# A change to a kernel

A Trainium2 kernel in raw Bass. Each change is traced through the code before it is run; then its result is given, and at the end why.

## The inputs

The reference program's inputs, by name, type and shape:

~~~text
x: float32 [4, 512, 128]
ctx_1024: float32 [4, 77, 128]
L0_attn_Wq: float32 [128, 128]
L0_attn_Wk: float32 [128, 128]
L0_attn_Wv: float32 [128, 128]
L0_attn_Wo: float32 [128, 128]
L0_xattn_Wq: float32 [128, 128]
L0_xattn_bq: float32 [128]
L0_xattn_Wk: float32 [128, 128]
L0_xattn_bk: float32 [128]
L0_xattn_Wv: float32 [128, 128]
L0_xattn_bv: float32 [128]
L0_xattn_Wo: float32 [128, 128]
L0_xattn_bo: float32 [128]
L0_ffn_gate_w: float32 [8, 128]
L0_ffn_w1: float32 [8, 128, 256]
L0_ffn_w2: float32 [8, 256, 128]
L0_ffn_w3: float32 [8, 128, 256]
L1_attn_Wq: float32 [128, 128]
L1_attn_Wk: float32 [128, 128]
L1_attn_Wv: float32 [128, 128]
L1_attn_Wo: float32 [128, 128]
L1_attn_bo: float32 [128]
L1_attn_proj: float32 [16, 32, 8]
L1_xattn_ln_gamma: float32 [128]
L1_xattn_ln_beta: float32 [128]
L1_xattn_w_q: float32 [128, 1024]
L1_xattn_w_kv: float32 [128, 2048]
L1_xattn_w_out: float32 [1024, 128]
L1_xattn_b_out: float32 [128]
L1_xattn_gate: float32 [1]
L1_ffn_scores: float32 [512, 8]
L1_ffn_expert_weights: float32 [512, 2]
L1_ffn_expert_indices: int32 [512, 2]
L1_ffn_w1: float32 [8, 128, 512]
L1_ffn_w2: float32 [8, 512, 128]
L1_ffn_bias: float32 [128]
L2_attn_Wq: float32 [1024, 128]
L2_attn_Wk: float32 [1024, 128]
L2_attn_Wv: float32 [1024, 128]
L2_attn_pre_proj: float32 [16, 16]
L2_attn_post_proj: float32 [16, 16]
L2_attn_mem_k: float32 [16, 64, 64]
L2_attn_mem_v: float32 [16, 64, 64]
L2_attn_Wout: float32 [128, 1024]
L2_attn_bout: float32 [128]
L2_xattn_w_q: float32 [128, 128]
L2_xattn_b_q: float32 [128]
L2_xattn_w_k: float32 [128, 128]
L2_xattn_b_k: float32 [128]
L2_xattn_w_v: float32 [128, 128]
L2_xattn_b_v: float32 [128]
L2_xattn_w_o: float32 [128, 128]
L2_xattn_b_o: float32 [128]
L2_ffn_wr: float32 [128, 8]
L2_ffn_br: float32 [8]
L2_ffn_w1: float32 [8, 128, 512]
L2_ffn_b1: float32 [8, 512]
L2_ffn_w2: float32 [8, 512, 128]
L2_ffn_b2: float32 [8, 128]
L3_attn_Wq: float32 [128, 128]
L3_attn_bq: float32 [128]
L3_attn_Wk: float32 [128, 128]
L3_attn_bk: float32 [128]
L3_attn_Wv: float32 [128, 128]
L3_attn_bv: float32 [128]
L3_attn_Wo: float32 [128, 128]
L3_attn_bo: float32 [128]
L3_attn_prior_lambda: float32 []
L3_xattn_Wq: float32 [128, 128]
L3_xattn_Wk: float32 [128, 128]
L3_xattn_Wv: float32 [128, 128]
L3_xattn_Wo: float32 [128, 128]
L3_xattn_bo: float32 [128]
L3_ffn_router_w: float32 [8, 128]
L3_ffn_experts_bias: float32 [8]
L3_ffn_w1: float32 [8, 128, 256]
L3_ffn_w3: float32 [8, 128, 256]
L3_ffn_w2: float32 [8, 256, 128]
L3_ffn_sw1: float32 [1, 128, 256]
L3_ffn_sw3: float32 [1, 128, 256]
L3_ffn_sw2: float32 [1, 256, 128]
~~~

## The kernel

This version passes the check below. Parts that the changes do not touch are left out, as marked.

~~~python
from contextlib import ExitStack
import numpy as np
import concourse.bass as bass
from concourse import mybir
F32 = mybir.dt.float32
I32 = mybir.dt.int32
ALU = mybir.AluOpType
ACT = mybir.ActivationFunctionType
AX = mybir.AxisListType.X
P = 128
D = 128
B = 4
S = 512
NT = S // P
NH = 16
SC = 77
E = 8
BANK = 512
# ... lines 19 to 21 left out
def columns(*pieces):
    at, out = 0, {}
# ... lines 24 to 43 left out
ROWS, NROWS = columns(("zero", D), ("x0_bv", D), ("x0_bo", D), ("a1_bo", D), ("x1_bo", D), ("f1_b", D), ("a2_bo", D),
# ... lines 45 to 48 left out
    def row(self, name, at=0, n=None):
# ... lines 50 to 62 left out
class Step:
# ... lines 64 to 72 left out
    def sb(self, name, shape, dt=F32):
        return self.ctx.enter_context(self.nc.sbuf_tensor(f"{name}_{self.index}", shape, dt))
    def ps(self, name, shape):
        return self.ctx.enter_context(self.nc.psum_tensor(f"{name}_{self.index}", shape, F32))
    def sem(self, name):
        s = self.ctx.enter_context(self.nc.semaphore(f"{name}_{self.index}", num=FIRST_SEM + len(self.sems)))
# ... lines 79 to 84 left out
def begin(core, index, step):
    nc = core.nc
    with nc.Block() as block:
        @block.sync
        def _(sp):
            k = core.order.index(index)
            if k + 1 < len(core.order):
                nxt = core.order[k + 1]
                sp.dma_start(core.arena[nxt % 2][:, 0:WIDTHS[nxt]], core.packed[nxt]).then_inc(core.arrived[nxt % 2], 16)
            sp.wait_ge(core.arrived[index % 2], 16 * (k // 2 + 1))
class Norm:
    def __init__(self, st, affine=False):
        self.st, self.affine = st, affine
# ... lines 98 to 146 left out
    def scalar(self, act, bank):
        act.wait_ge(self.turned, 1)
        act.activation(self.xnT[:], bank[:, 0:S], ACT.Copy).then_inc(self.xnT_ready, 1)
def normalise_first(core, name):
    with ExitStack() as ctx:
        st = Step(core, ctx, name, {})
        norm = Norm(st)
        done = st.sem("dve_done")
        with core.nc.Block() as block:
            @block.vector
            def _(dve):
                chain = Chain(dve, done)
                norm.statistics(dve, chain, core.X[:, 0])
                norm.normalise(dve, chain, core.X[:, 0])
            @block.gpsimd
            def _(pool):
                norm.gpsimd(pool)
        st.end_pass()
def self_attention(core, index, pieces, rows, rope):
    nc = core.nc
    dh = 8
# ... lines 168 to 172 left out
    with ExitStack() as ctx:
        st = Step(core, ctx, index, pieces)
        norm = Norm(st)
        QT, KT, VT = st.sb("QT", [P, S]), st.sb("KT", [P, S]), st.sb("VT", [P, S])
# ... lines 177 to 186 left out
        O, OT = st.sb("O", [P, NT, D]), st.sb("OT", [P, S])
        ps_s = st.ps("ps_s", [P, 3, BANK])
        ps_t = st.ps("ps_t", [P, 3, BANK])
        ps_o = st.ps("ps_o", [P, BANK])
# ... lines 191 to 196 left out
        o_ready, o_turned, oT_ready, out_made, v_turned, v_ready = (st.sem(n) for n in (
# ... lines 198 to 202 left out
        else:
            addend_v = addend
            with nc.Block() as block:
                @block.vector
                def _(dve):
                    gauss = st.piece("gauss").rearrange("p (t s) -> p t s", t=NT)
                    for t in range(NT):
                        dve.tensor_scalar(addend[:, t, :], gauss[:, t, :], st.piece("lam"), -1.0, ALU.mult, ALU.mult)
        def kept(engine, u):
            engine.wait_ge(kept_v if u % 2 else kept_a, u // 2 + 1)
        with nc.Fori(0, B) as b:
            with nc.Block() as block:
                @block.gpsimd
                def _(pool):
                    norm.gpsimd(pool)
                @block.tensor
                def _(pe):
                    norm.tensor(pe, ps_m)
                    pe.wait_ge(norm.xnT_ready, 1)
                    for name, bank in (("wk", ps_s[:, 1, :]), ("wq", ps_s[:, 0, :]), ("wv", ps_s[:, 2, :])):
                        pe.matmul(bank, st.piece(name), norm.xnT[:], start=True, stop=True).then_inc(qkv_made, 1)
# ... lines 224 to 265 left out
                    pe.wait_ge(oT_ready, 1)
# ... lines 267 to 271 left out
                def _(act):
                    norm.scalar(act, ps_m)
                    dest = (raw[:, 0, :], raw[:, 1, :]) if rope else (QT[:], KT[:])
                    for n, i in enumerate((1, 0)):
                        act.wait_ge(qkv_made, n + 1)
                        act.activation(dest[i], ps_s[:, i, :], ACT.Identity, bias=st.piece(("bq", "bk")[i])).then_inc(qkv_kept, 1)
                    act.wait_ge(qkv_made, 3)
                    act.activation(VT[:], ps_s[:, 2, :], ACT.Identity, bias=st.piece("bv")).then_inc(qkv_kept, 1)
                    for step in range(NU + KEEP):
                        u = step
                        if u < NU:
                            h, t = divmod(u, NT)
                            act.wait_ge(shifted, u + 1)
                            if u >= NPR:
                                act.wait_ge(turned, u - NPR + 1)
                            act.activation(pr[:, u % NPR, 0:width[t]], sc[:, u % NSC, 0:width[t]], ACT.Exp,
                                           bias=low[:, u:u + 1], scale=-1.0, accum_out=den[:, h, t:t + 1]).then_inc(exped, 1)
                        u = step - KEEP
                        if u >= 0 and u % 2 == 0:
                            act.wait_ge(turned, u + 1)
                            if u >= NPT:
                                act.wait_ge(weighted, u - NPT + 1)
                            n = width[u % NT]
                            act.activation(PTs[:, u % NPT, 0:n], ps_t[:, u % 3, 0:n], ACT.Copy).then_inc(kept_a, 1)
                    act.wait_ge(o_turned, 1)
                    act.activation(OT[:], ps_m[:], ACT.Copy).then_inc(oT_ready, 1)
                @block.vector
                def _(dve):
                    chain = Chain(dve, dve_done)
                    if rope:
# ... lines 302 to 307 left out
                        chain.done(dve.tensor_tensor(KT[:], KT[:], rot[:, 1, :], ALU.add))
                        dve.tensor_tensor(QT[:], QT[:], rot[:, 0, :], ALU.add).then_inc(keys_ready, 1)
# ... lines 310 to 312 left out
                    def mask_keys(h):
                        dve.tensor_scalar(KM[:, h, :], KT[:], core.const("head8")[:, h:h + 1], -scale, ALU.mult,
# ... lines 315 to 347 left out
                    pv = ps_o[:].rearrange("p (t h d) -> p t h d", t=NT, h=NH)
                    for t in range(NT):
                        dve.tensor_tensor(ov[:, t], pv[:, t], rden[:, :, t].unsqueeze(2).to_broadcast([P, NH, dh]),
# ... lines 351 to 355 left out
def cross_attention(core, index, pieces, rows, dh):
    nc = core.nc
    NJ = NH * dh // P
    scale = float(dh) ** -0.5
    wide = dh == 64
    G = 4
    head_mask = "head64" if wide else "head8"
    with ExitStack() as ctx:
        st = Step(core, ctx, index, pieces)
        norm = Norm(st, affine=wide)
        cT = st.sb("cT", [P, SC])
        QT = st.sb("QT", [P, NJ, S])
        KM = st.sb("KM", [P, NH, SC])
        V = st.sb("V", [SC, NJ * P])
# ... lines 370 to 373 left out
        O, OT = st.sb("O", [P, 2, NJ * P]), st.sb("OT", [P, 2, NJ, P])
# ... lines 375 to 377 left out
        ps_o = st.ps("ps_o", [P, 2, BANK])
        dve_done = st.sem("dve_done")
        ctx_ready, q_made, q_kept, k_made, k_kept, v_made, v_kept = (st.sem(n) for n in (
            "ctx_ready", "q_made", "q_kept", "k_made", "k_kept", "v_made", "v_kept"))
        scored, shifted, exped, summed, turned, kept = (st.sem(n) for n in (
            "scored", "shifted", "exped", "summed", "turned", "kept"))
        weighted, o_ready, o_turned, oT_ready, out_made, added = (st.sem(n) for n in (
            "weighted", "o_ready", "o_turned", "oT_ready", "out_made", "added"))
        ident = core.const("ident")
        begin(core, index, st)
        if wide:
            with nc.Block() as block:
                @block.scalar
                def _(act):
                    act.activation(gate[:], st.piece("gate"), ACT.Tanh)
        def weight(name, j):
            c, _ = pieces[name]
            return st.w[:, c + j * P:c + (j + 1) * P]
        NO = max(1, NJ // 4)
        with nc.Fori(0, B) as b:
            with nc.Block() as block:
                @block.gpsimd
                def _(pool):
                    norm.gpsimd(pool, 2 if wide else 1)
                @block.tensor
                def _(pe):
                    pe.wait_ge(ctx_ready, 1)
                    for j in range(NJ):
                        if j >= 2:
                            pe.wait_ge(k_kept, (j - 1) * (NH // NJ))
                        pe.matmul(ps_o[:, j % 2, 0:SC], weight("wk", j), cT[:], start=True, stop=True).then_inc(k_made, 1)
                    n = min(BANK, NJ * P)
                    c, _ = pieces["wv"]
                    for j in range(NJ * P // n):
                        pe.matmul(ps_s[0:SC, j, 0:n], cT[:], st.w[:, c + j * n:c + (j + 1) * n], start=True, stop=False)
                        pe.matmul(ps_s[0:SC, j, 0:n], core.ones[:, 0:SC], core.row(rows["bv"], j * n, n),
# ... lines 414 to 416 left out
                    for j in range(NJ):
                        if j >= 2:
                            pe.wait_ge(q_kept, j - 1)
                        pe.matmul(ps_s[:, 2 + j % 2, :], weight("wq", j), norm.xnT[:], start=True, stop=True).then_inc(q_made, 1)
                    pe.wait_ge(k_kept, NH)
                    pe.wait_ge(v_kept, NJ * P // n)
                    pe.wait_ge(q_kept, NJ)
                    def scores(t):
                        if t >= 1:
                            pe.wait_ge(shifted, t)
                        for g in range(NH // G):
                            if wide:
                                for h in range(g * G, (g + 1) * G):
                                    ins = pe.matmul(ps_s[:, g, (h % G) * SC:(h % G + 1) * SC], QT[:, h // 2, t * P:(t + 1) * P],
                                                    KM[:, h, :], start=True, stop=True)
                            else:
                                ins = pe.matmul(ps_s[:, g, 0:G * SC], QT[:, 0, t * P:(t + 1) * P],
# ... lines 434 to 444 left out
                    def weigh(t):
# ... lines 446 to 448 left out
                        for h in range(NH):
                            at = h * dh
                            ins = pe.matmul(ps_o[:, at // BANK, at % BANK:at % BANK + dh], PTs[:, t % 2, h, :],
                                            V[:, at:at + dh], start=True, stop=True)
                        ins.then_inc(weighted, 1)
                    def project(t):
                        pe.wait_ge(o_ready, t + 1)
                        if t >= 1:
                            pe.wait_ge(added, t)
                        pe.wait_ge(kept, min(4 * (t + 2), 4 * NT))
                        for g in range(NO):
                            for j in range(g * 4, min((g + 1) * 4, NJ)):
                                ins = pe.transpose(ps_t[:, g, (j % 4) * P:(j % 4 + 1) * P], O[:, t % 2, j * P:(j + 1) * P], ident)
                        ins.then_inc(o_turned, 1)
                        pe.wait_ge(oT_ready, t + 1)
                        for j in range(NJ):
                            pe.matmul(ps_t[:, 0, 0:D], OT[:, t % 2, j, :], weight("wo", j), start=(j == 0), stop=False)
                        pe.matmul(ps_t[:, 0, 0:D], core.ones[:, :], core.row(rows["bo"]), start=False, stop=True).then_inc(out_made, 1)
                    scores(0)
                    for t in range(NT + 1):
                        if t < NT:
                            if t >= 2:
                                pe.wait_ge(added, t - 1)
# ... lines 472 to 480 left out
                def _(act):
                    act.activation(cT[:], core.ctxT[:, b], ACT.Copy).then_inc(ctx_ready, 1)
                    n = min(BANK, NJ * P)
                    for j in range(NJ * P // n):
                        act.wait_ge(v_made, j + 1)
                        act.activation(V[:, j * n:(j + 1) * n], ps_s[0:SC, j, 0:n], ACT.Copy).then_inc(v_kept, 1)
                    norm.scalar(act, ps_t[:, 0, :])
                    for j in range(NJ):
                        act.wait_ge(q_made, j + 1)
                        act.activation(QT[:, j, :], ps_s[:, 2 + j % 2, :], ACT.Identity, bias=st.piece("bq")[:, j:j + 1]).then_inc(q_kept, 1)
                    for t in range(NT + 1):
                        if t < NT:
                            act.wait_ge(shifted, t + 1)
                            if t >= 2:
                                act.wait_ge(turned, 4 * (t - 1))
                                act.wait_ge(summed, t - 1)
                            act.activation(pr[:, t % 2], sc[:, t % 2], ACT.Exp, scale=scale).then_inc(exped, 1)
                            for g in range(NH // G):
                                act.wait_ge(turned, 4 * t + g + 1)
                                if t >= 2:
                                    act.wait_ge(weighted, t - 1)
                                act.activation(PTs[:, t % 2, g * G:(g + 1) * G, :].rearrange("p h s -> p (h s)"),
                                               ps_t[0:SC, (4 * t + g) % 2, :], ACT.Copy).then_inc(kept, 1)
                        if t >= 1:
                            act.wait_ge(o_turned, t)
                            for g in range(NO):
                                m = min(4, NJ)
                                ins = act.activation(OT[:, (t - 1) % 2, g * 4:g * 4 + m, :].rearrange("p j s -> p (j s)"),
                                                     ps_t[:, g, 0:m * P], ACT.Copy)
                            ins.then_inc(oT_ready, 1)
                @block.vector
                def _(dve):
                    chain = Chain(dve, dve_done)
                    for j in range(NJ):
                        dve.wait_ge(k_made, j + 1)
                        for h in range(j * (NH // NJ), (j + 1) * (NH // NJ)):
                            dve.tensor_scalar(KM[:, h, :], ps_o[:, j % 2, 0:SC], st.piece("bk")[:, j:j + 1],
# ... lines 518 to 530 left out
                    def normalise(t):
# ... lines 532 to 539 left out
                        src = ps_o[:].rearrange("p c n -> p (c n)")[:, 0:NJ * P].rearrange("p (h d) -> p h d", h=NH)
                        dve.tensor_tensor(O[:, t % 2].rearrange("p (h d) -> p h d", h=NH), src,
                                          rden[:, t, :].unsqueeze(2).to_broadcast([P, NH, dh]), ALU.mult).then_inc(o_ready, 1)
                    shift(0)
                    for t in range(NT + 1):
# ... lines 545 to 552 left out
                        if t >= 1:
                            x = core.X[:, b, t - 1, :]
                            dve.wait_ge(out_made, t)
                            if wide:
                                dve.scalar_tensor_tensor(x, ps_t[:, 0, 0:D], gate[:], x, ALU.mult, ALU.add).then_inc(added, 1)
                            else:
                                dve.tensor_tensor(x, ps_t[:, 0, 0:D], x, ALU.add).then_inc(added, 1)
            st.end_pass()
def feed_forward(core, index, pieces, routing):
# ... lines 562 to 569 left out
    with ExitStack() as ctx:
        st = Step(core, ctx, index, pieces)
        norm = Norm(st)
        hT = st.sb("hT", [P, 2, NK, S])
        act_h = st.sb("act_h", [P, 2, S])
# ... lines 575 to 587 left out
        routed, lx_ready, ex_ready, up_made, act_made, hid_ready, down_made, added = (st.sem(n) for n in (
            "routed", "lx_ready", "ex_ready", "up_made", "act_made", "hid_ready", "down_made", "added"))
        begin(core, index, st)
        def w_up(name, e, k):
            c, _ = pieces[name]
            return st.w[:, c + (e * NK + k) * P:c + (e * NK + k + 1) * P]
        with nc.Fori(0, passes) as b:
            with nc.Block() as block:
                @block.gpsimd
                def _(pool):
                    norm.gpsimd(pool, 0 if given else 1)
                @block.tensor
                def _(pe):
                    norm.tensor(pe, ps_r)
                    pe.wait_ge(norm.xnT_ready, 1)
                    if not given:
                        c, _ = pieces["router"]
# ... lines 605 to 619 left out
                    def down(e):
                        pe.wait_ge(hid_ready, (e + 1) * NK)
                        if e >= 2:
                            pe.wait_ge(added, NT * (e - 1))
# ... lines 624 to 638 left out
                def _(act):
                    norm.scalar(act, ps_r)
                    if routing in ("softmax2", "top2softmax"):
                        act.wait_ge(lx_ready, 1)
                        act.activation(e_x[:], e_x[:], ACT.Exp).then_inc(ex_ready, 1)
                    for e in range(NE):
                        for k in range(NK):
                            i = e * NK + k
                            act.wait_ge(up_made, i + 1)
                            if gated:
                                if i >= 2:
                                    act.wait_ge(hid_ready, i - 1)
                                act.activation(act_h[:, i % 2, :], ps_a[:, i % 2, :], ACT.Silu).then_inc(act_made, 1)
                            else:
                                if e >= 2:
                                    act.wait_ge(down_made, e - 1)
                                bias = st.piece("b1")[:, i:i + 1] if "b1" in pieces else 0.0
                                act.activation(hT[:, e % 2, k, :], ps_a[:, i % 2, :], ACT.Gelu, bias=bias).then_inc(hid_ready, 1)
                @block.vector
                def _(dve):
# ... lines 659 to 718 left out
                    def accumulate(e):
                        dve.wait_ge(down_made, e + 1)
                        for t in range(NT):
                            x = core.X[:, b, t, :]
                            if e >= 1:
                                dve.wait_ge(added, NT * (e - 1) + t + 1)
                            dve.scalar_tensor_tensor(x, ps_y[:, e % 2, t * D:(t + 1) * D], cw[:, t, e:e + 1], x,
                                                     ALU.mult, ALU.add).then_inc(added, 1)
# ... lines 727 to 742 left out
        if given:
            with nc.Block() as block:
                @block.tensor
                def _(pe):
                    pe.matmul(ps_r[:, 0:D], core.ones[:, :], core.row("f1_b"), start=True, stop=True).then_inc(routed, 1)
                @block.vector
                def _(dve):
                    dve.wait_ge(routed, 1)
                    x = core.X[:].rearrange("p b t d -> p (b t) d")
                    dve.tensor_tensor(x, ps_r[:, 0:D].unsqueeze(1).to_broadcast([P, B * NT, D]), x, ALU.add)
# ... lines 753 to 755 left out
def favor_attention(core, index):
    nc = core.nc
    pieces = FAVOR
    dh, M = 8, 32
# ... lines 760 to 762 left out
    with ExitStack() as ctx:
        st = Step(core, ctx, index, pieces)
        norm = Norm(st)
        proj = st.sb("proj", [P, NH, M])
        qkT = st.sb("qkT", [P, 2, S])
        sq = st.sb("sq", [P, 2, S])
# ... lines 769 to 776 left out
        O, OT = st.sb("O", [P, NT, D]), st.sb("OT", [P, S])
# ... lines 778 to 781 left out
        ps_o = st.ps("ps_o", [P, 2, BANK])
# ... lines 783 to 787 left out
        q_turned, qT_ready, weighted, o_ready, o_turned, oT_ready, out_made = (st.sem(n) for n in (
            "q_turned", "qT_ready", "weighted", "o_ready", "o_turned", "oT_ready", "out_made"))
        ident = core.const("ident")
        begin(core, index, st)
        with nc.Block() as block:
            @block.vector
            def _(dve):
                for h in range(NH):
                    dve.tensor_scalar(proj[:, h, :], st.piece("proj"), core.const("head8")[:, h:h + 1], None, ALU.mult)
                for t in range(NT):
                    dve.memset(V1[:, t, D:D + 1], 1.0)
        with nc.Fori(0, B) as b:
            with nc.Block() as block:
                @block.gpsimd
                def _(pool):
                    norm.gpsimd(pool)
                @block.tensor
                def _(pe):
                    norm.tensor(pe, ps_t)
                    pe.wait_ge(norm.xnT_ready, 1)
                    for name, bank in (("wk", ps_f[:, 0, :]), ("wq", ps_f[:, 1, :]), ("wv", ps_k[:, 0, :])):
                        pe.matmul(bank, st.piece(name), norm.xnT[:], start=True, stop=True).then_inc(qkv_made, 1)
# ... lines 810 to 833 left out
                    for t in range(NT):
# ... lines 835 to 845 left out
                        for j in range(NF):
                            ins = pe.matmul(ps_o[:, t % 2, 0:D + NH], phT[:, t % 2, j, :], KV[:, j, :],
# ... lines 848 to 853 left out
                    pe.wait_ge(oT_ready, 1)
                    for t in range(NT):
                        pe.matmul(ps_n[:, t * D:(t + 1) * D], OT[:, t * P:(t + 1) * P], st.piece("wo"), start=True, stop=False)
# ... lines 857 to 859 left out
                def _(act):
                    norm.scalar(act, ps_t)
                    scale = float(dh) ** -0.5
                    for i in range(2):
                        act.wait_ge(qkv_made, i + 1)
                        act.activation(qkT[:, i, :], ps_f[:, i, :], ACT.Copy, scale=scale).then_inc(qkv_kept, 1)
                        act.activation(sq[:, i, :], ps_f[:, i, :], ACT.Square, scale=scale).then_inc(qkv_kept, 1)
                    act.wait_ge(qkv_made, 3)
                    act.activation(O[:].rearrange("p t d -> p (t d)"), ps_k[:, 0, :], ACT.Copy).then_inc(qkv_kept, 1)
                    act.wait_ge(v_turned, 1)
                    act.activation(V1[:, :, 0:D], ps_t[:].rearrange("p (t d) -> p t d", t=NT), ACT.Copy).then_inc(v_ready, 1)
                    for u in range(2 * NT):
                        act.wait_ge(shifted, u + 1)
                        if u >= 2:
                            act.wait_ge(phi_ready, u - 1)
                        act.activation(ph[:, u % 2, :], sh[:, u % 2, :], ACT.Exp).then_inc(exped, 1)
                    for t in range(NT):
                        act.wait_ge(q_turned, t + 1)
                        if t >= 2:
                            act.wait_ge(weighted, t - 1)
                        act.activation(phT[:, t % 2].rearrange("p j s -> p (j s)"), ps_t[:], ACT.Copy).then_inc(qT_ready, 1)
                    act.wait_ge(o_turned, 1)
                    act.activation(OT[:], ps_t[:], ACT.Copy).then_inc(oT_ready, 1)
                @block.vector
                def _(dve):
# ... lines 885 to 918 left out
                    for t in range(NT):
                        dve.wait_ge(weighted, t + 1)
                        chain.done(dve.tensor_scalar(rden[:, t, :], ps_o[:, t % 2, D:D + NH], EPS, None, ALU.add))
# ... lines 922 to 924 left out
                        dve.tensor_tensor(O[:, t, :].rearrange("p (h d) -> p h d", h=NH), ps_o[:, t % 2, 0:D].rearrange("p (h d) -> p h d", h=NH),
                                          rden[:, t, :].unsqueeze(2).to_broadcast([P, NH, dh]), ALU.mult).then_inc(o_ready, 1)
# ... lines 927 to 930 left out
def talking_attention(core, index):
    nc = core.nc
    pieces = TALK
    dh, NM, TOP = 64, 64, 64
    NJ = NH * dh // P
    Q = 64
    R = 8
    NUNIT, NG = S // Q, Q // R
    NGROUP = NUNIT * NG
    LAG_E, LAG_M = 3, 6
    scale = float(dh) ** -0.5
# ... lines 942 to 946 left out
    def unit(q):
        return (NUNIT - q) % NUNIT
    def rows_of(q, c):
        return NM if c == NT else max(0, min(P, Q * (unit(q) + 1) - P * c))
    def chunks(q):
        return [c for c in range(NC) if rows_of(q, c)]
    def width(g):
        return NM + Q * unit(g // NG) + R * (g % NG + 1)
# ... lines 955 to 966 stand in the diff
        A = st.sb("A", [P, 4, NM + S])
# ... lines 968 to 976 stand in the diff
        ps_o = st.ps("ps_o", [P, BANK])
        ps_x = st.ps("ps_x", [P, BANK])
        dve_done = st.sem("dve_done")
        made, kept, qk_made, st_kept, turned, s_kept, mixed, m_kept = (st.sem(n) for n in (
            "made", "kept", "qk_made", "st_kept", "turned", "s_kept", "mixed", "m_kept"))
        step = (st.sem("step_even"), st.sem("step_odd"))
        nb_ready, exped, chosen, cleared, post_ready, back, at_kept = (st.sem(n) for n in (
            "nb_ready", "exped", "chosen", "cleared", "post_ready", "back", "at_kept"))
        weighted, oT_ready, out_made, added, q_made, q_kept = (st.sem(n) for n in (
            "weighted", "oT_ready", "out_made", "added", "q_made", "q_kept"))
        ident = core.const("ident")
        begin(core, index, st)
# ... lines 989 to 997 stand in the diff
            cs = chunks(g // NG)
            return [cs[:4], cs[4:]] if len(cs) > 4 else [cs]
        def back_before(g):
            return sum(len(back_parts(x)) for x in range(g))
        def v_parts(n):
            return [n] if n < 2 * NT else []
        def st_parts(n):
            q, k = n // NG + 1, n % NG
            if q >= NUNIT:
                return []
            first = NG - len(chunks(q))
            return [(q, k - first)] if k >= first else []
        def q_made_by(n):
            return 1 + sum(1 for x in range(min(n, NGROUP)) for _, i in st_parts(x) if i == 0)
        def outputs_by(n):
            return max(0, (n - LAG_M + 1) // NG)
        def st_done(n):
            return st_before(1) + sum(len(st_parts(x)) for x in range(n))
        with nc.Fori(0, B) as b:
            with nc.Block() as block:
                @block.gpsimd
                def _(pool):
                    def bias(g):
                        pool.wait_ge(step[g % 2], STEPS * (g // 2) + 2)
                        if g >= 4:
                            pool.wait_ge(exped, g - 3)
                        pool.tensor_scalar(nb[:, g % 4:g % 4 + 1], top[:, g % 4, 0, 0:1], -scale, 0.0, ALU.mult,
                                           ALU.add).then_inc(nb_ready, 1)
                    def clear(g):
                        w, wu = width(g), NM + Q * (unit(g // NG) + 1)
                        if w < wu:
                            if g >= 4:
                                pool.wait_ge(back, back_before(g - 3))
                            pool.memset(A[:, g % 4, w:wu], 0.0).then_inc(cleared, 1)
                    def weights(g):
                        pool.wait_ge(chosen, g + 1)
                        if g >= 4:
                            pool.wait_ge(back, back_before(g - 3))
                        pool.tensor_scalar(post[:, g % 4, :], st.piece("post"), rden[:, g % 4:g % 4 + 1], 0.0, ALU.mult,
                                           ALU.add).then_inc(post_ready, 1)
                    for g in range(0, NGROUP, 2):
                        for part in (bias, clear, weights):
                            part(g)
                            part(g + 1)
                        if g == NORM_AT:
                            norm.gpsimd(pool)
                @block.tensor
                def _(pe):
                    norm.tensor(pe, ps_x)
                    pe.wait_ge(norm.xnT_ready, 1)
                    for i in range(NJ):
                        if i >= 2:
                            pe.wait_ge(kept, i - 1)
                        c = wcol["wk"] + i * P
                        pe.matmul(ps_c[:, i % 2, :], st.w[:, c:c + P], norm.xnT[:], start=True, stop=True).then_inc(made, 1)
                    def values(i):
                        t, half = divmod(i, 2)
                        c = wcol["wv"] + half * BANK
                        pe.matmul(ps_c[:, 0, :], norm.xnT[:, t * P:(t + 1) * P], st.w[:, c:c + BANK],
# ... lines 1057 to 1063 stand in the diff
                                            norm.xnT[:, unit(q) * Q:(unit(q) + 1) * Q], start=True, stop=True)
                        ins.then_inc(q_made, 1)
# ... lines 1066 to 1078 stand in the diff
                        cs = chunks(q)
                        pe.wait_ge(st_kept, st_before(q + 1))
                        if g >= 1:
                            pe.wait_ge(s_kept, 2 * g)
                        for c in cs:
                            r = rows_of(q, c)
                            out = ps_t[:, 1, 0:NM] if c == NT else ps_t[:, 0, c * P:c * P + r]
                            ins = pe.transpose(out, ST[0:r, q % 2, c, k].rearrange("p h r -> p (h r)"), ident[0:r, 0:r])
                        ins.then_inc(turned, 1)
                    def mix(g):
# ... lines 1089 to 1092 left out
                        pe.matmul(ps_m[:, 1, 0:NM], st.piece("pre"), S1[:, g % 2, 0:NM], start=True, stop=True)
                        pe.matmul(ps_m[:, 0, 0:w - NM], st.piece("pre"), S1[:, g % 2, NM:w], start=True, stop=True).then_inc(mixed, 1)
                    def mix_back(g):
                        q = g // NG
                        pe.wait_ge(post_ready, g + 1)
                        if g % NG != NG - 1:
                            pe.wait_ge(cleared, g + 1 - g // NG)
                        for i, part in enumerate(back_parts(g)):
                            n = back_before(g) + i
                            if n >= 2:
                                pe.wait_ge(at_kept, n - 1)
                            for x, c in enumerate(part):
                                r = rows_of(q, c)
                                cols = slice(0, NM) if c == NT else slice(NM + c * P, NM + c * P + r)
                                ins = pe.matmul(ps_c[0:r, n % 2, x * P:(x + 1) * P], A[:, g % 4, cols], post[:, g % 4, :],
# ... lines 1108 to 1126 stand in the diff
                            pe.matmul(out, OT[:, j, :], st.w[:, c:c + D], start=(j == 0), stop=False)
                        pe.matmul(out, core.ones[:, 0:Q], core.row("a2_bo"), start=False, stop=True).then_inc(out_made, 1)
                    pe.wait_ge(kept, NJ)
                    for n in range(len(chunks(0))):
                        pe.wait_ge(st_kept, n)
                        unit_scores(0, n, 0)
                    for n in range(NGROUP + LAG_M):
# ... lines 1134 to 1136 left out
                        g = n - LAG_M
                        if g >= 0:
                            pe.wait_ge(st_kept, st_done(n))
                            pe.wait_ge(kept, NJ + min(2 * NT, n))
                            mix_back(g)
                            if g % NG == NG - 1:
                                unit_out(g // NG)
                        for i in v_parts(n):
                            pe.wait_ge(st_kept, st_done(n))
                            pe.wait_ge(kept, NJ + i)
                            if g >= 0:
                                pe.wait_ge(at_kept, back_before(g + 1))
                            values(i)
                        for q, i in st_parts(n):
                            pe.wait_ge(st_kept, st_done(n))
                            pe.wait_ge(kept, NJ + min(2 * NT, n + 1))
                            if g >= 0:
                                pe.wait_ge(at_kept, back_before(g + 1))
                            unit_scores(q, i, n)
                @block.scalar
                def _(act):
                    norm.scalar(act, ps_x)
                    for i in range(NJ):
                        act.wait_ge(made, i + 1)
                        act.activation(KT[:, i, :], ps_c[:, i % 2, :], ACT.Copy).then_inc(kept, 1)
                    def keep_values(i):
                        t, half = divmod(i, 2)
                        act.wait_ge(made, NJ + i + 1)
                        act.activation(V[:, t, half * BANK:(half + 1) * BANK], ps_c[:, 0, :], ACT.Copy).then_inc(kept, 1)
# ... lines 1166 to 1179 stand in the diff
                        if g >= 2:
                            act.wait_ge(mixed, g - 1)
                        act.activation(S1[:, g % 2, 0:NM], ps_t[:, 1, 0:NM], ACT.Copy).then_inc(s_kept, 1)
                        act.activation(S1[:, g % 2, NM:w], ps_t[:, 0, 0:w - NM], ACT.Copy).then_inc(s_kept, 1)
                        act.wait_ge(mixed, g + 1)
                        if g >= NDT:
                            act.wait_ge(chosen, g - NDT + 1)
                        act.activation(Dt[:, g % NDT, 0:NM], ps_m[:, 1, 0:NM], ACT.Copy).then_inc(m_kept, 1)
                        act.activation(Dt[:, g % NDT, NM:w], ps_m[:, 0, 0:w - NM], ACT.Copy).then_inc(m_kept, 1)
# ... lines 1189 to 1195 left out
                    def keep_back(g):
                        q, k = divmod(g, NG)
                        for i, part in enumerate(back_parts(g)):
                            n = back_before(g) + i
# ... lines 1200 to 1202 left out
                            full = [x for x, c in enumerate(part) if rows_of(q, c) == P]
                            rest = [x for x, c in enumerate(part) if rows_of(q, c) != P]
                            src = ps_c[:, n % 2, :].rearrange("p (c h r) -> p c h r", c=4, h=NH)
# ... lines 1206 to 1209 left out
                            for r, c, x, m in todo:
                                for y in range(m):
                                    ins = act.activation(AT[0:r, c + y, :, k * R:(k + 1) * R], src[0:r, x + y], ACT.Copy)
                            ins.then_inc(at_kept, 1)
                    for n in range(len(chunks(0))):
                        keep_unit(0, n)
                    for n in range(NGROUP + LAG_M):
                        if n < NGROUP:
                            keep_scores(n)
                        if 0 <= n - LAG_E < NGROUP:
                            exponentials(n - LAG_E)
                        g = n - LAG_M
                        if g >= 0:
# ... lines 1223 to 1229 stand in the diff
                            keep_unit(q, i)
                @block.vector
                def _(dve):
                    chain = Chain(dve, dve_done)
                    def residual(q):
                        rows = slice(64 * (unit(q) % 2), 64 * (unit(q) % 2) + 64)
                        x = core.X[rows, b, unit(q) // 2, :]
                        dve.wait_ge(out_made, q + 1)
                        dve.tensor_tensor(x, ps_x[rows, 0:D], x, ALU.add).then_inc(added, 1)
# ... lines 1239 to 1253 left out
                    def choose(g):
# ... lines 1255 to 1257 left out
                        if g >= 4:
                            dve.wait_ge(back, back_before(g - 3))
# ... lines 1260 to 1266 left out
                    for g in range(0, NGROUP, 2):
# ... lines 1268 to 1280 left out
                        if (g + 2) % NG == 0 and g >= NG:
                            residual(g // NG - 1)
# ... lines 1283 to 1285 left out
                    residual(NUNIT - 1)
            st.end_pass()
def build(nc, ins, out):
    core = Core()
    core.nc = nc
    core.order = list(SUBLAYERS)
    core.packed = {i: ins[f"w{i}"] for i in core.order}
    with ExitStack() as ctx:
        def sb(name, shape, dt=F32):
            return ctx.enter_context(nc.sbuf_tensor(name, shape, dt))
# ... lines 1296 to 1300 left out
        core.rows = sb("rows", [1, NROWS])
# ... lines 1302 to 1308 left out
        with nc.Block() as block:
            @block.sync
            def _(sp):
                first = core.order[0]
                sp.dma_start(core.X[:].rearrange("p b t d -> p (b t d)"), ins["x"]).then_inc(loaded, 16)
                sp.dma_start(core.consts[:], ins["consts"]).then_inc(loaded, 16)
                sp.dma_start(core.arena[first % 2][:, 0:WIDTHS[first]], core.packed[first]).then_inc(core.arrived[first % 2], 16)
                sp.dma_start(core.rows[:], ins["rows"]).then_inc(loaded, 16)
                sp.dma_start(core.ctxT[:].rearrange("p b s -> p (b s)"), ins["ctxT"]).then_inc(loaded, 16)
                sp.dma_start(core.indices[:].rearrange("p t k -> p (t k)"), ins["indices"]).then_inc(loaded, 16)
                sp.wait_ge(loaded, 5 * 16)
            @block.vector
            def _(dve):
                dve.memset(core.ones[:], 1.0)
# ... lines 1323 to 1325 left out
        with nc.Block() as block:
            @block.sync
            def _(sp):
                sp.dma_start(out, core.X[:].rearrange("p b t d -> p (b t d)")).then_inc(stored, 16)
                sp.wait_ge(stored, 16)
# ... lines 1331 to 1344 left out
def _tokens(x):
    return x.reshape(-1, P, x.shape[-1]).transpose(1, 0, 2).reshape(P, -1)
def _pack(pieces, given):
    total = max(c + n for c, n in pieces.values())
    out = np.zeros((P, total), np.float32)
    for name, (c, n) in pieces.items():
        if name in given:
# ... lines 1352 to 1360 stand in the diff
def _constants():
    p = np.arange(P)
    consts = _pack(CONST, {
        "ident": np.eye(P, dtype=np.float32),
        "head8": (p[:, None] // 8 == np.arange(NH)[None]).astype(np.float32),
        "head64": (p[:, None] // 64 == np.arange(NH)[None] % 2).astype(np.float32),
        "expert_no": np.broadcast_to(np.arange(E, dtype=np.float32), (P, E)),
# ... lines 1368 to 1370 left out
    pos = np.arange(S, dtype=np.float32)
# ... lines 1372 to 1376 left out
    k = np.arange(S, dtype=np.float32)[None, None]
    causal = np.where(k > q, BIG, 0.0).astype(np.float32)
    gauss = np.zeros((P, NT, S), np.float32)
# ... lines 1380 to 1383 left out
def _layouts(a):
# ... lines 1385 to 1405 left out
    ins = {
# ... lines 1407 to 1411 left out
                            "blk": favor_blocks, "blkh": favor_heads}),
        "w4": _pack(ATT64, {"wq": a["L1_xattn_w_q"], "wk": kv[:, :1024], "wv": kv[:, 1024:], "wo": tiles(a["L1_xattn_w_out"]),
                            "gamma": spread(a["L1_xattn_ln_gamma"]), "beta": spread(a["L1_xattn_ln_beta"]),
                            "gate": spread(a["L1_xattn_gate"])}),
        "w5": _pack(FF1, {"w1": up(a["L1_ffn_w1"]), "w2": down(a["L1_ffn_w2"]),
                          "weights": _tokens(a["L1_ffn_expert_weights"])}),
        "w6": _pack(TALK, {"wq": a["L2_attn_Wq"].T, "wk": a["L2_attn_Wk"].T, "wv": a["L2_attn_Wv"].T,
# ... lines 1419 to 1425 stand in the diff
        "w9": _pack(SELF_PRIOR, {**att("L3_attn_", cap, "bq", "bk", "bv"), "gauss": gauss,
                                 "lam": np.broadcast_to(a["L3_attn_prior_lambda"].reshape(1, 1), (P, 1))}),
        "w10": _pack(ATT8, att("L3_xattn_", cap)),
        "w11": _pack(FF3, {k: (up if k != "w2" else down)(np.concatenate([a["L3_ffn_" + k], a["L3_ffn_s" + k]]))
                           for k in ("w1", "w3", "w2")} | {"router": a["L3_ffn_router_w"].T}),
    }
    rows = np.zeros((1, NROWS), np.float32)
    for name, source in (("x0_bv", "L0_xattn_bv"), ("x0_bo", "L0_xattn_bo"), ("a1_bo", "L1_attn_bo"), ("x1_bo", "L1_xattn_b_out"),
# ... lines 1434 to 1437 left out
        rows[0, c:c + n] = a[source].reshape(-1)
    ins |= {"x": _tokens(a["x"]), "consts": consts, "rows": rows, "ctxT": a["ctx_1024"].transpose(2, 0, 1).reshape(P, -1),
            "indices": _tokens(a["L1_ffn_expert_indices"])}
    return ins
def kernel(**inputs):
# ... lines 1443 to 1447 left out
    ins = {k: nc.dram_tensor(f"{k}_dram", v.shape, mybir.dt.from_np(v.dtype), kind="ExternalInput").ap()
           for k, v in used.items()}
# ... lines 1450 to 1452 left out
    return np.ascontiguousarray(r.results[0]["out_dram"].reshape(P, B, NT, D).transpose(1, 2, 0, 3).reshape(B, S, D))
~~~

## The check

Each version is built for the chip and then run in the instruction-level simulator with its race detector on. The run must end, and the outputs must be finite and agree with the reference within bounds. A version can fail by a data race, a semaphore race, a deadlock, NaN or inf, wrong values, a read of memory that it has not written, or a refusal by the build. The simulator fills memory that was never written with NaN and refuses most reads of bytes that still belong to an earlier tile.

## Change 1, to the kernel above

~~~diff
--- before.py
+++ after.py
@@ -955,12 +955,15 @@
     with ExitStack() as ctx:
         st = Step(core, ctx, index, pieces)
         norm = Norm(st)
-        QT = st.sb("QT", [P, 2, NJ, Q])
+        QB = st.sb("QB", [P, 2, NJ, 2, Q])
         KT = st.sb("KT", [P, NJ, S])
         spare = core.arena[(index + 1) % 2][:, NATT8:ARENA]
         V = spare[:, 0:NT * NJ * P].rearrange("p (t n) -> p t n", t=NT)
         W = spare[:, NT * NJ * P:NT * NJ * P + 2 * (NM + S)].rearrange("p (a n) -> p a n", a=2)
         S1 = spare[:, NT * NJ * P + 2 * (NM + S):NT * NJ * P + 4 * (NM + S)].rearrange("p (a n) -> p a n", a=2)
+        at = NT * NJ * P + 4 * (NM + S)
+        post = spare[:, at:at + 4 * P].rearrange("p (a n) -> p a n", a=4)
+        OT = spare[:, at + 4 * P:at + 4 * P + NJ * Q].rearrange("p (j s) -> p j s", j=NJ)
         ST = st.sb("ST", [P, 2, NC, NG, NH, R])
         Dt = st.sb("Dt", [P, NDT, NM + S])
         Ex = st.sb("Ex", [P, 3, NM + S])
@@ -968,9 +971,7 @@
         top = st.sb("top", [P, 4, ROUNDS, 8])
         nb = st.sb("nb", [P, 4])
         den, rden = st.sb("den", [P, 2]), st.sb("rden", [P, 4])
-        post = st.sb("post", [P, 4, P])
         AT = st.sb("AT", [P, NC, NH, Q])
-        OT = st.sb("OT", [P, NJ, Q])
         ps_t = st.ps("ps_t", [P, 2, BANK])
         ps_m = st.ps("ps_m", [P, 2, BANK])
         ps_c = st.ps("ps_c", [P, 2, BANK])
@@ -989,9 +990,12 @@
         print("SBUF left", nc.sbuf_bytes_remaining() if callable(nc.sbuf_bytes_remaining) else nc.sbuf_bytes_remaining)
         wcol = {n: pieces[n][0] for n in pieces}
         memk = st.piece("memk").rearrange("p (j m) -> p j m", j=NJ)
-        def keys(par, j, c, n):
-            rows = slice(64 * par, 64 * par + 64)
-            return memk[rows, j, :] if c == NT else KT[rows, j, c * P:c * P + n]
+        def keys(j, c, n):
+            return memk[:, j, :] if c == NT else KT[:, j, c * P:c * P + n]
+        with nc.Block() as block:
+            @block.vector
+            def _(dve):
+                dve.memset(QB[:], 0.0)
         def st_before(q):
             return sum(len(chunks(x)) for x in range(q))
         def back_parts(g):
@@ -1057,7 +1061,7 @@
                                   start=True, stop=True).then_inc(made, 1)
                     def queries(q, n):
                         if n > 0:
-                            pe.wait_ge(oT_ready, outputs_by(n))
+                            pe.wait_ge(oT_ready, 4 * outputs_by(n))
                         for j in range(NJ):
                             c = wcol["wq"] + j * P
                             ins = pe.matmul(ps_o[:, j * Q:(j + 1) * Q], st.w[:, c:c + P],
@@ -1066,13 +1070,12 @@
                     def unit_scores(q, n, at):
                         if n == 0:
                             queries(q, at)
-                            pe.wait_ge(q_kept, q + 1)
+                            pe.wait_ge(q_kept, 2 * (q + 1))
                         c = chunks(q)[n]
                         r = rows_of(q, c)
                         for j in range(NJ):
-                            for par in range(2):
-                                ins = pe.matmul(ps_c[0:r, par, j * Q:(j + 1) * Q], keys(par, j, c, r),
-                                                QT[64 * par:64 * par + 64, q % 2, j, :], start=True, stop=True)
+                            ins = pe.matmul(ps_c[0:r, j // 4, (j % 4) * P:(j % 4 + 1) * P], keys(j, c, r),
+                                            QB[:, q % 2, j].rearrange("p a s -> p (a s)"), start=True, stop=True)
                         ins.then_inc(qk_made, 1)
                     def turn(g):
                         q, k = divmod(g, NG)
@@ -1108,19 +1111,20 @@
                                                 start=True, stop=True)
                             ins.then_inc(back, 1)
                     def unit_out(q):
-                        pe.wait_ge(q_kept, min(NUNIT, q_made_by((q + 1) * NG - 1 + LAG_M)))
-                        pe.wait_ge(at_kept, back_before((q + 1) * NG))
+                        pe.wait_ge(q_kept, 2 * q_made_by((q + 1) * NG - 1 + LAG_M))
+                        if q >= 1:
+                            pe.wait_ge(added, q)
                         cs = chunks(q)
-                        for k in range(NH):
+                        for j in range(NJ):
+                            bank = ps_o if j < 4 else ps_x
                             for n, c in enumerate(cs):
                                 r = rows_of(q, c)
-                                v = st.w[0:r, wcol["memv"] + k * dh:wcol["memv"] + (k + 1) * dh] if c == NT else V[0:r, c, k * dh:(k + 1) * dh]
-                                ins = pe.matmul(ps_o[64 * (k % 2):64 * (k % 2) + 64, (k // 2) * Q:(k // 2 + 1) * Q], v,
-                                                AT[0:r, c, k, :], start=(n == 0), stop=(n == len(cs) - 1))
+                                v = st.w[0:r, wcol["memv"] + j * P:wcol["memv"] + (j + 1) * P] if c == NT else V[0:r, c, j * P:(j + 1) * P]
+                                ins = pe.matmul(bank[:, (j % 4) * P:(j % 4 + 1) * P], v,
+                                                AT[0:r, c, 2 * j:2 * j + 2, :].rearrange("p h s -> p (h s)"),
+                                                start=(n == 0), stop=(n == len(cs) - 1))
                         ins.then_inc(weighted, 1)
-                        pe.wait_ge(oT_ready, q + 1)
-                        if q >= 1:
-                            pe.wait_ge(added, q)
+                        pe.wait_ge(oT_ready, 4 * (q + 1))
                         out = ps_x[64 * (unit(q) % 2):64 * (unit(q) % 2) + 64, 0:D]
                         for j in range(NJ):
                             c = wcol["wo"] + j * D
@@ -1166,14 +1170,17 @@
                     def keep_unit(q, n):
                         if n == 0:
                             act.wait_ge(q_made, q + 1)
-                            act.activation(QT[:, q % 2].rearrange("p j s -> p (j s)"), ps_o[:], ACT.Copy).then_inc(q_kept, 1)
+                            made_q = ps_o[:].rearrange("p (j s) -> p j s", j=NJ)
+                            for par in range(2):
+                                rows = slice(64 * par, 64 * par + 64)
+                                act.activation(QB[rows, q % 2, :, par, :], made_q[rows], ACT.Copy).then_inc(q_kept, 1)
                         c = chunks(q)[n]
                         r = rows_of(q, c)
                         act.wait_ge(qk_made, st_before(q) + n + 1)
                         if q >= 2:
                             act.wait_ge(turned, (q - 1) * NG)
                         act.activation(ST[0:r, q % 2, c].rearrange("p k h r -> p h k r"),
-                                       ps_c[0:r].rearrange("p a (j k r) -> p (a j) k r", j=NJ, k=NG), ACT.Copy).then_inc(st_kept, 1)
+                                       ps_c[0:r].rearrange("p a (h k r) -> p (a h) k r", h=NJ, k=NG), ACT.Copy).then_inc(st_kept, 1)
                     def keep_scores(g):
                         w = width(g)
                         act.wait_ge(turned, g + 1)
@@ -1223,7 +1230,12 @@
                             keep_back(g)
                             if g % NG == NG - 1:
                                 act.wait_ge(weighted, g // NG + 1)
-                                act.activation(OT[:].rearrange("p j s -> p (j s)"), ps_o[:], ACT.Copy).then_inc(oT_ready, 1)
+                                for half, bank in enumerate((ps_o, ps_x)):
+                                    o = bank[:].rearrange("p (j a s) -> p j a s", j=4, a=2)
+                                    for par in range(2):
+                                        rows = slice(64 * par, 64 * par + 64)
+                                        act.activation(OT[rows, 4 * half:4 * half + 4, :], o[rows, :, par, :],
+                                                       ACT.Copy).then_inc(oT_ready, 1)
                         for i in v_parts(n):
                             keep_values(i)
                         for q, i in st_parts(n):
@@ -1352,9 +1364,8 @@
             a = given[name]
             out[:a.shape[0], c:c + n] = a.reshape(a.shape[0], n)
     return out
-def _spread_heads(w, heads):
+def _spread_heads(w):
     out = np.zeros((NH, 8, NH, 8), np.float32)
-    w = w[heads]
     for i in range(8):
         out[:, i, :, i] = w
     return out.reshape(P, P)
@@ -1419,7 +1430,7 @@
                            "wo": tiles(a["L2_attn_Wout"].T),
                            "memk": a["L2_attn_mem_k"].reshape(8, 2, 64, 64).transpose(1, 3, 0, 2).reshape(P, 512),
                            "memv": a["L2_attn_mem_v"].transpose(1, 0, 2).reshape(64, 1024),
-                           "pre": _spread_heads(a["L2_attn_pre_proj"], [*range(0, NH, 2), *range(1, NH, 2)]), "post": _spread_heads(a["L2_attn_post_proj"], list(range(NH)))}),
+                           "pre": _spread_heads(a["L2_attn_pre_proj"]), "post": _spread_heads(a["L2_attn_post_proj"])}),
         "w7": _pack(ATT8, att("L2_xattn_", low, "b_q", "b_k")),
         "w8": _pack(FF2, {"w1": up(a["L2_ffn_w1"]), "w2": down(a["L2_ffn_w2"]), "router": a["L2_ffn_wr"],
                           "b1": a["L2_ffn_b1"].reshape(E, 4, P).transpose(2, 0, 1).reshape(P, -1)}),
~~~

### Trace

1. Hunks in order.
 - Buffers: `QT` [P,2,NJ,Q] becomes `QB` [P,2,NJ,2,Q]; `post` and `OT` move into `spare`, in the other arena past NATT8.
 - `keys` drops `par`; a new vector block does `memset(QB[:], 0.0)`.
 - `queries`: the `oT_ready` target is times 4. `unit_scores`: the `q_kept` target is times 2, with one 128-column matmul per j into `ps_c`.
 - `unit_out`: `q_kept` is doubled, the `at_kept` wait is deleted, `added` moves up, and outputs go to `ps_o` and `ps_x`.
 - `keep_unit`: two half-partition copies into `QB`; a new head split of `ps_c`.
 - ACT loop: four copies into `OT` from two banks.
 - Host: `pre` and `post` in natural head order.

2. Space. `QB` is 2*8*2*64 = 2048 floats, 8 KiB against 4 KiB; `post` (2 KiB) and `OT` (2 KiB) leave, so the separate total is unchanged. Inside `spare`: 4*8*128 = 4096, plus 4*576 = 2304, gives `at` = 6400; `post` ends at 6912 and `OT` at 7424. ARENA and NATT8 are on left-out lines. FF2 packs `w1` and `w2` at 8*4*128 = 4096 each plus small pieces, and ATT8 shows four 128-wide matrices and biases, so about 514 + 7424 = 7938 fits in about 8230 if ARENA is the widest layout. `begin` prefetches only `0:WIDTHS[nxt]` of that arena, which is disjoint from `spare` if NATT8 is that width. No fault is shown.

3. Who zeroes the off-diagonal halves of `QB`? The memset covers all of it, in its own Block before the Fori, in the same form as favor's `proj` setup. Thereafter ACT writes only `QB[rows, q % 2, :, par, :]`, so rows 0-63 with a=1 and rows 64-127 with a=0 stay zero through every b. This closes.

4. Scores. For j=5 the lhsT is `KT[:, 5, ...]` [128, r] and the moving operand is [128, 128]. The output is bank 1, columns 128:256. Column a*64+s holds head 2j+a, since the other 64 rows contribute zero. Columns over both banks are (2j+a)*64+s, so `(a h)` with h=8 gives natural heads 0..15. The host `pre` loses its even/odd permutation to match. Each matmul is a single-shot start, so clearing bits in the bank leaves its neighbours' data alone, as the Trainium skill's page "PSUM — Partial Sum Buffer" says `first_mm` clears bits and not data. Correct.

5. Counts of `q_kept`. `keep_unit` increments twice per unit; `unit_scores` waits 2*(q+1). Does dropping `min(NUNIT, ...)` overshoot? `st_parts` yields i==0 once for each q from 1 to 7, so `q_made_by` tops out at 8 and the wait at 16 = 2*8. For q=0 the argument is 7+6 = 13. q=1 has five chunks, first=3, so x=3 counts; q=2 has first=3, so x=11 counts. The result is 3, wait 6. ACT's n=11 trip supplies it before n=13. No hang.

6. Head outputs. For j=0..3, `bank` is `ps_o`; for 4..7, `ps_x`. V columns j*128..j*128+127 against `AT[0:r, c, 2j:2j+2]` give a 128x128 block whose diagonal 64x64 quarters are wanted. ACT takes `o[rows, :, par, :]` into `OT[rows, 4*half:4*half+4]`, which selects exactly those. Accumulation over chunks finishes one j before the next start in that bank. `oT_ready` rises 4 per unit and PE waits 4*(q+1). Arithmetic is sound.

7. `ps_x` reuse. Does unit 1 overwrite `ps_x` before `residual(0)` reads it? `if q >= 1: pe.wait_ge(added, q)` now stands before the first such matmul. `residual(0)` sits in DVE's trip g=14, needs only `out_made` 1, and PE waits for it at n=21. For q=7, `added` 7 comes from `residual(6)` at g=62. The projection overwrites `ps_x` only after `oT_ready` 4*(q+1), so ACT's reads are finished. At the start, `xnT_ready` precedes any reuse. No race or cycle here.

8. The removed line: `pe.wait_ge(at_kept, back_before((q + 1) * NG))`. `AT` is written by ACT in `keep_back`, `act.activation(AT[0:r, c + y, :, k * R:(k + 1) * R], ...)`, then `ins.then_inc(at_kept, 1)`. PE reads all 64 columns of `AT[0:r, c, 2 * j:2 * j + 2, :]`. Does another wait order them?
 For q=0, unit is 0 and `chunks(0)` = [0, 4], one part per group. At n=13, g=7: `mix_back(7)` has part n=7 and waits `at_kept` >= 6, so parts 0..5 only. It issues its matmuls, incrementing `back` to 8, and `unit_out(0)` follows at once. Parts 6 and 7, columns 48:64 of `AT`, are uncovered.

9. The remaining candidates. `q_kept` >= 6 is met by ACT's `keep_unit(2, 0)` at n=11, before `keep_back(6)` at n=12 and `keep_back(7)` at n=13 in ACT's queue. The `st_kept` and `kept` waits stand before `mix_back(7)`, while `keep_back(7)` consumes the result of that `mix_back`; no earlier wait can cover it. `added` is skipped at q=0. The `at_kept` waits of the same trip in the `v_parts` and `st_parts` branches come after `unit_out`. Nothing printed between `mix_back(7)` and the `AT` matmuls waits on ACT's copy of part 7.

10. Middle and last trips. For q=3 (unit 5, 384 rows), `chunks` has four entries, one part per group; the last part is again open. For q=1 there are five chunks, two parts per group, so `mix_back(15)` leaves its own two parts open. `added` >= q belongs to unit q-1. At q=7, g=63, the last two parts are likewise open. The overlap occurs in every unit.

11. What appears first? In the first pass PE may read `AT` columns that have not yet been written, giving NaN and a later bad output; but the access pair itself, an ACT write and a PE read of the same SBUF bytes with no semaphore between, is unordered on every schedule. The Trainium skill's "Trainium Architecture — The Big Picture" says engines run in parallel and synchronise only through semaphores.

12. Weighing. Space, masking, head order, counts and `ps_x` reuse hold on the printed lines. The certain fault is the lost `at_kept` wait: PE's weighting matmuls race ACT's writes to `AT`. A data race is the forecast, with NaN from unwritten columns as its possible consequence.

Verdict before the run: it fails with a data race (chance of passing: 4 in 100).

### Result

The version read memory that it had not written, or went out of bounds.

~~~text
RuntimeError: Attempt to read data for sbuf tensor AT_6 (id: 114) accessed memory that's partially uninitialized
~~~

## Trying a fix

Step 8 found this fault. `AT_6` in the message is the `AT` buffer of step index 6, and its uninitialized part fits the columns of parts 6 and 7, 48:64, which `unit_out(0)` reads without the deleted `at_kept` wait.

~~~diff
--- before.py
+++ after.py
@@ -1113,4 +1113,5 @@
                     def unit_out(q):
                         pe.wait_ge(q_kept, 2 * q_made_by((q + 1) * NG - 1 + LAG_M))
+                        pe.wait_ge(at_kept, back_before((q + 1) * NG))
                         if q >= 1:
                             pe.wait_ge(added, q)
~~~

The wait asks for every part of units 0 to q, 8 parts at q=0, before any matmul reads `AT`. ACT raises the last count in `keep_back` before it waits on `weighted`, so no cycle forms. The remaining risk is a second fault hidden behind the early stop, in the `ps_x` reuse or the `OT` copies; the printed counts show none. Chance of passing: 91 in 100.

The patched version passed the check.

The run confirms that the restored wait cures the fault; a chip was not tried. It adds no more order than the full read of `AT` needs, keeps the rest of the change, and gives up starting the weighting matmuls before ACT's last copy. The try's cause is too wide: "parts 6 and 7, 48:64". Part 6 is already covered by `pe.wait_ge(st_kept, st_done(n))`, so only part 7, columns 56:64, lies open.

## Why change 1 failed

The check's rule decides: bytes must be written before they are read. Before the change, `pe.wait_ge(at_kept, back_before((q + 1) * NG))` held PE until ACT had filled `AT` for the unit. A chip would be harmed: the Trainium skill's architecture page says engines run in parallel and synchronise only through semaphores. In the first pass units 0 and 1 could take unwritten bytes (unit 1 reads chunks that unit 0 does not fill); elsewhere a unit could take old weights, with no error (not run).

The trace in hindsight. Steps 8 to 10 reach the real cause, and these counts hold on a recount: `at_kept` 6, `q_kept` 6, `back` 8, and the last two parts open at q=1 and q=7. At q=3 the last part is open; whether the one before it is open turns on the waits in `mix`, which are left out.

Step 8 is wrong that part 6 is uncovered at q=0. The `st_kept` wait before `mix_back(7)` needs `st_done(13)` = 9 counts, and ACT gives the ninth at n=12 after `keep_back(6)`.

The fault that misled the verdict is in the ranking of steps 11 and 12. Step 11 says PE "may read `AT` columns that have not yet been written, giving NaN and a later bad output". It assumed without checking that the read would go through and surface as NaN, and put the unordered pair first. The check states that a read of memory the version has not written is itself a failure.

Step 9 had already shown that part 7's copy depends on `mix_back(7)`, immediately before `unit_out(0)` on PE. `AT` is an `st.sb` buffer whose only printed writer is `keep_back`, so in the first pass part 7's columns could still be unwritten at that read. The race is real as well; the same deleted wait causes it, and the patched version has it back.

To carry over. When a change rewrites a consumer and drops a wait, find which parts of the buffer the remaining waits cover. If the first trip reads a part never written before, the unwritten read may be reported ahead of the race.
